# A change to a kernel

A Trainium2 kernel in raw Bass. Each change is traced through the code before it is run; then its result is given, and at the end why.

## The kernel

This version passes the check below. Parts that the changes do not touch are left out, as marked.

~~~python
from contextlib import ExitStack, contextmanager
import concourse.bass as bass
from concourse import mybir
F32 = mybir.dt.float32
F16 = mybir.dt.float16
BF16 = mybir.dt.bfloat16
I32 = mybir.dt.int32
ALU = mybir.AluOpType
ACT = mybir.ActivationFunctionType
AX = mybir.AxisListType
RMAX = bass.bass_isa.ReduceOp.max
P = 128
# ... lines 13 to 18 stand in the diff
CG = P // W
ROWS = CG * W
GB = ROWS // CG
BATCH = 7
# ... lines 23 to 25 left out
LEAK = 0.2
FAR = 1.0e6
def graph_layers(nc, x, src, dst, edge_type, W_msg, b_msg, edge_embed, W_ih, W_hh, b_ih, b_hh,
                 fc_weight, attn, eps, out):
    N, D = x.shape
# ... lines 31 to 33 left out
    NG = -(-E // (P * GROUP))
    TILES = NG * GROUP
    QN = QUAD * NODES
    NQ = -(-N // QN)
    NTL = NQ * QUAD
    SPANS = -(-N // P)
    NPAD = NTL * NODES
    MAXB = NG * SPANS
    KW = -(-(MAXB + 1) // P)
    GC = NG - 1
    CT = GC * GROUP
    CGN = CT // CG
    NBK = -(-CT // ROWS)
    CTX = NBK * P
    LO = P - NT
    HI = -(-N // LO)
    HW = HI * W
    PW = 3 * D + NT
    XROW = PW + 1
    WIDE = max(NPAD, NTL * D, HI * ROWS, 4 * CTX)
    assert CT == CGN * CG and CGN % 2 == 0 and (2 * CG) % RING == 0 and (2 * CG) % CB == 0
    assert N + P <= NPAD + 1 and HW <= 512 and PW <= 512 and NBK <= 16 and 3 * CTX <= NTL * D
    assert N * 2203 < 2 ** 24 and all(n * 2203 >> 18 == n // LO for n in range(N))
    rows = nc.dram_tensor("rows", [NPAD, 2 * D], F32).ap()
    parts = nc.dram_tensor("parts", [NPAD, 3 * D], BF16).ap()
    first_of = nc.dram_tensor("first_of", [1, P * KW], I32).ap()
# ... lines 60 to 65 stand in the diff
            return ctx.enter_context(nc.sbuf_tensor(name, shape, dt))
        def psum(name, shape, dt, ctx):
            return ctx.enter_context(nc.psum_tensor(name, shape, dt))
        def sem(name):
            return whole.enter_context(nc.semaphore(name))
        nodes = sb("nodes", [NODES, NTL, D], F32)
        work = sb("work", [P, WIDE], F32)
        sums = sb("sums", [P, max(NPAD, 4 * CTX)], F32)
        small_rows = sb("small_rows", [P, max(NPAD, HI * D)], F32)
        counts = small_rows[0:NT, :]
        src_tab = sb("src_tab", [P, TILES], I32)
        bodies_i = sb("bodies_i", [P, 1], I32)
        trips_i = sb("trips_i", [P, 1], I32)
        skip_i = sb("skip_i", [P, 1], I32)
        iota_f = sb("iota_f", [P, P], F32)
        ident = sb("ident", [P, P], F32)
        ident_b = sb("ident_b", [P, P], BF16)
# ... lines 83 to 94 left out
        dl = sb("dl", [P, GROUP], F32)
        idx = sb("idx", [P, NC, CHUNK], I32)
        chunk_begun = sem("chunk_begun")
        @contextmanager
        def every_body(eng):
            bodies = eng.value_load(bodies_i[0:1, 0:1], min_val=1, max_val=MAXB)
            with eng.Fori(0, bodies) as k:
                yield k
        def node_of(eng, k):
            return eng.value_load(first_of[:, bass.ds(k, 1)], min_val=0, max_val=N - 1)
        def column(eng, k):
            return eng.value_load(column_of[:, bass.ds(k, 1)], min_val=0, max_val=TILES - GROUP)
# ... lines 107 to 114 left out
        with ExitStack() as ph:
# ... lines 116 to 187 left out
            turned = sem("turned0")
# ... lines 189 to 209 left out
            with nc.Block() as block:
                @block.sync
                def _(sp):
# ... lines 213 to 230 left out
                    for tab_i, edges in ((dst_i, dst), (src_tab, src), (type_i, edge_type)):
# ... lines 232 to 235 left out
                        at = full * P * GROUP
# ... lines 237 to 260 left out
                def _(pool):
# ... lines 262 to 287 left out
                def _(act):
# ... lines 289 to 330 left out
                def _(pe):
                    def turn(what):
                        for b in range(NBK):
                            t = pe.transpose(in_banks(b), what[:, b, :], ident[0:ROWS, 0:ROWS])
                        t.then_inc(turned, 1)
# ... lines 336 to 349 left out
                    for g in range(GB):
                        mm = pe.matmul(small_ps[0:ROWS, 256 + g * NBK:256 + (g + 1) * NBK],
# ... lines 352 to 361 left out
                def _(dve):
# ... lines 363 to 525 left out
        with layer0 as ph:
# ... lines 527 to 529 left out
            now = sb("now", [P, 2, 3, CG], F32, ph)
# ... lines 531 to 543 left out
            at_now = sb("at_now", [P, 1], I32, ph)
# ... lines 545 to 560 left out
            body_in = sem("body_in")
            body_begun = sem("body_begun")
# ... lines 563 to 578 left out
            with nc.Block() as block:
                @block.sync
                def _(sp):
# ... lines 582 to 590 left out
                    with every_left(sp) as k:
                        at_body = sp.snap(body, min_val=0, max_val=P * KW - 1)
                        col = column(sp, at_body)
# ... lines 594 to 611 left out
                def _(pool):
                    pool.memset(nodes[:, ft:NTL, :], 0.0).then_inc(nodes_set, 1)
                    pool.memset(sums[:, 0:NPAD], 0.0).then_inc(zeroed0, 1)
                    pool.memset(counts[:, 0:NPAD], 0.0).then_inc(zeroed0, 1)
                    with every_left(pool) as k:
                        for c in range(NC):
                            pool.wait_ge(idx_in[c], 16 * k + 16)
                            pool.sem_inc(chunk_begun, 1)
                            for i in range(CHUNK):
                                pool.indirect_dma_start(
                                    got[:, c, i, :], None, x,
                                    bass.IndirectOffsetOnAxis(ap=idx[:, c, i:i + 1], axis=0)
                                ).then_inc(gathered[c], 16)
                @block.vector
                def _(dve):
# ... lines 627 to 639 left out
                    def base_of(g):
                        return dve.value_load(base_i[:].rearrange("o b g -> o (b g)")[:, bass.ds(g, 1)],
                                              min_val=0, max_val=N - 1)
                    def make_pair(k, first):
                        for h in range(2):
# ... lines 645 to 648 left out
                            at = None if first else base_of(g - 2)
# ... lines 650 to 682 left out
                    with every_left(dve) as k:
# ... lines 684 to 687 left out
                        at = dve.value_load(at_now[0:1, 0:1], min_val=0, max_val=N - 1)
# ... lines 689 to 711 left out
                def _(act):
# ... lines 713 to 746 left out
                def _(pe):
                    def apply(g, h, b0, b1):
                        for b in range(b0, b1):
                            mm = pe.matmul(span_ps[0:ROWS, h, 0:PW], cols_sb[:, h, b, :], x_parts[:, b, 0:PW],
# ... lines 751 to 791 left out
                    with every_left(pe) as k:
                        for c in range(NC):
# ... lines 794 to 797 left out
                            for i in range(CHUNK):
# ... lines 799 to 801 left out
                                mm = pe.matmul(sum_ps[:, 0:P], got[:, c, i, :], hot[:, c % 2, i, :],
                                               start=(n == 0), stop=(n == GROUP - 1))
                            mm.then_inc(summed, 1)
        with ExitStack() as ph:
            msg = sb("msg", [P, QN], F32, ph)
            r_s = sb("r_s", [P, QN], F32, ph)
# ... lines 808 to 827 left out
            with nc.Block() as block:
                @block.tensor
                def _(pe):
# ... lines 831 to 854 left out
                def _(act):
# ... lines 856 to 861 left out
                    with act.Fori(0, NQ) as q:
# ... lines 863 to 866 left out
                        act.activation(r_s[:], r_ps[:, 0:QN], ACT.Sigmoid, bias=brz[:, 0:1]).then_inc(r_done, 1)
                        act.wait_ge(gates, 3 * q + 6)
                        act.wait_ge(y_done, 4 * q + 4)
                        act.activation(z_s[:], z_ps[:, 0:QN], ACT.Sigmoid, bias=brz[:, 1:2]).then_inc(z_done, 1)
                        act.wait_ge(pre_done, 2 * q + 4)
                        act.activation(n_s[:], t_s[:], ACT.Tanh, bias=bih[:, 2:3]).then_inc(n_done, 1)
                @block.vector
                def _(dve):
                    dve.sem_inc(pre_done, 2)
                    dve.sem_inc(y_done, 4)
                    with dve.Fori(0, NQ) as q:
# ... lines 878 to 880 left out
                        dve.scalar_tensor_tensor(out=t_s[:], in0=h_ps[:, 0:QN], scalar=bhh[:, 2:3], in1=r_s[:],
                                                 op0=ALU.add, op1=ALU.mult).then_inc(pre_done, 1)
                        dve.wait_ge(pre_done, 2 * q + 3)
                        dve.tensor_tensor(t_s[:], t_s[:], i_ps[:, 0:QN], ALU.add).then_inc(pre_done, 1)
                        dve.wait_ge(n_done, q + 1)
                        dve.wait_ge(z_done, q + 2)
                        dve.tensor_tensor(d_s[:], work[:, cols], n_s[:], ALU.subtract).then_inc(y_done, 1)
                        dve.wait_ge(y_done, 4 * q + 5)
                        dve.tensor_tensor(d_s[:], d_s[:], z_s[:], ALU.mult).then_inc(y_done, 1)
                        dve.wait_ge(y_done, 4 * q + 6)
                        dve.tensor_tensor(d_s[:], d_s[:], n_s[:], ALU.add).then_inc(y_done, 1)
                        dve.wait_ge(y_done, 4 * q + 7)
                        dve.tensor_tensor(work[:, cols], work[:, cols], d_s[:], ALU.add).then_inc(y_done, 1)
        with ExitStack() as ph:
# ... lines 895 to 901 left out
            with nc.Block() as block:
                @block.tensor
                def _(pe):
                    for q in range(NQ):
                        pe.wait_ge(y_copied, q + 1)
                        for i in range(QUAD):
                            tile = q * QUAD + i
                            pe.matmul(deg_ps[:, tile:tile + 1], counts[:, tile * NODES:(tile + 1) * NODES],
                                      ones[0:NT, :], start=True, stop=True)
                            t = pe.transpose(y_ps[:, q % 2, i, :], work[:, tile * NODES:(tile + 1) * NODES], ident[:])
                        t.then_inc(y_turned, 1)
                @block.scalar
                def _(act):
                    act.sem_inc(y_copied, 2)
                    for q in range(NQ):
                        act.wait_ge(y_turned, q + 1)
                        act.copy(nodes[:, q * QUAD:(q + 1) * QUAD, :], y_ps[:, q % 2, :, :]).then_inc(y_copied, 1)
                    act.wait_ge(spread, 1)
                    act.activation(rstd[:], rstd[:], ACT.Sqrt).then_inc(spread, 1)
                @block.vector
                def _(dve):
                    for q in range(NQ):
                        dve.wait_ge(y_copied, q + 3)
                        if q:
                            dve.wait_ge(aggr_done, QUAD * q)
                        for i in range(QUAD):
                            dve.bn_stats(stats[:, i, :], nodes[:, q * QUAD + i, :]).then_inc(stats_done, 1)
                        for i in range(QUAD):
                            dve.wait_ge(stats_done, QUAD * q + i + 1)
                            dve.bn_aggr(moments[:, q * QUAD + i, :], stats[:, i, :]).then_inc(aggr_done, 1)
                    dve.wait_ge(aggr_done, NTL)
                    dve.tensor_scalar(rstd[:], moments[:, :, 1], LN_EPS, None, ALU.add).then_inc(spread, 1)
                    dve.tensor_scalar(rdeg[:], deg_ps[:, 0:NTL], 1.0, None, ALU.max).then_inc(stats_done, 1)
                    dve.wait_ge(stats_done, NTL + 1)
# ... lines 936 to 943 stand in the diff
                    for b in range(2):
                        quad(h, b)
            if NQ % 2:
                quad(NQ // 2, 0)
        proj = work[0:NODES, 0:NTL * D].rearrange("p (t f) -> p t f", f=D)
        with ExitStack() as ph:
# ... lines 950 to 955 stand in the diff
            f_turned = sem("f_turned")
            f_copied = sem("f_copied")
            p_done = sem("p_done")
            p_copied = sem("p_copied")
# ... lines 960 to 966 stand in the diff
            with nc.Block() as block:
# ... lines 968 to 973 stand in the diff
                                                  rstd[:, t:t + 1], ALU.subtract, ALU.mult).then_inc(normed, 1)
                        if q >= 2:
                            n = q - 2
                            b, pr = n % 2, proj[:, n * QUAD:(n + 1) * QUAD, :]
                            dve.wait_ge(p_copied, n + 3)
                            dve.tensor_tensor(rest[:, b, :, :], pr, split[:, b, :, 0, :], ALU.subtract
                                              ).then_inc(cut, 1)
                            dve.wait_ge(cut, 3 * n + 1)
                            dve.tensor_copy(split[:, b, :, 1, :], rest[:, b, :, :]).then_inc(cut, 1)
                            dve.wait_ge(cut, 3 * n + 2)
                            dve.tensor_tensor(split[:, b, :, 2, :], rest[:, b, :, :], split[:, b, :, 1, :],
                                              ALU.subtract).then_inc(cut, 1)
                @block.tensor
                def _(pe):
# ... lines 988 to 993 stand in the diff
                            t = pe.transpose(f_ps[:, b, i * NODES:(i + 1) * NODES],
                                             nodes[:, q * QUAD + i, :],
                                             ident[0:NODES, 0:NODES])
# ... lines 997 to 999 left out
                        for i in range(QUAD):
                            mm = pe.matmul(p_ps[:, b, i, :], f_s[:, b, i * NODES:(i + 1) * NODES], wT[:, 1, :],
                                           start=True, stop=True)
                        mm.then_inc(p_done, 1)
                @block.scalar
                def _(act):
                    act.sem_inc(f_copied, 2)
                    act.sem_inc(p_copied, 2)
                    def copy_quad(h, b):
                        q = h * 2 + b
                        act.wait_ge(f_turned, q + 1)
                        act.wait_ge(p_done, q + 1)
                        act.copy(f_s[:, b, :], f_ps[:, b, 0:QN]).then_inc(f_copied, 1)
                        act.wait_ge(p_done, q + 3)
                        act.copy(proj[:, bass.ds(q * QUAD, QUAD), :], p_ps[:, b, :, :])
# ... lines 1015 to 1024 stand in the diff
                        q = h * 2 + b
                        t = bass.ds(q * QUAD, QUAD)
                        sp.wait_ge(normed, QUAD * q + QUAD)
                        sp.dma_start(rows_q[:, t, D:2 * D], nodes[:, t, :]).then_inc(feat_out, 16)
                        sp.wait_ge(p_copied, q + 3)
                        sp.dma_start(rows_q[:, t, 0:D], proj[:, t, :]).then_inc(proj_out, 16)
# ... lines 1031 to 1252 stand in the diff
            m_turned = sem("m_turned")
            steps = sem("steps")
            spread = sem("spread1")
# ... lines 1256 to 1259 left out
            HERE = NTL * 3 // 4 // QUAD * QUAD + QUAD if NQ > 4 else NTL
            def normalise(eng, tiles, done):
                for t in tiles:
                    eng.tensor_scalar(nodes[:, t, :], nodes[:, t, :], moments[:, t, 0:1], rstd[:, t:t + 1],
                                      ALU.subtract, ALU.mult).then_inc(done, 1)
            with nc.Block() as block:
                @block.tensor
                def _(pe):
                    for q in range(NQ):
                        if q >= 2:
                            pe.wait_ge(steps, S * (q - 2) + 2)
                        for i in range(QUAD):
                            tile = q * QUAD + i
                            t = pe.transpose(m_ps[:, q % 2, i, :], sums[:, tile * NODES:(tile + 1) * NODES], ident[:])
                        t.then_inc(m_turned, 1)
                @block.scalar
                def _(act):
                    act.wait_ge(spread, 1)
                    act.activation(rstd[:], rstd[:], ACT.Sqrt).then_inc(spread, 1)
                @block.vector
                def _(dve):
                    dve.sem_inc(steps, 1)
                    for q in range(NQ):
# ... lines 1283 to 1285 left out
                        dve.tensor_tensor(mean_s[:], m_ps[:, q % 2, :, :],
                                          rdeg[:, t].unsqueeze(2).to_broadcast([NODES, QUAD, D]), ALU.mult
                                          ).then_inc(steps, 1)
                        dve.wait_ge(steps, S * q + 2)
                        dve.scalar_tensor_tensor(out=nodes[:, t, :], in0=nodes[:, t, :], scalar=c_x[:],
                                                 in1=mean_s[:], op0=ALU.mult, op1=ALU.add).then_inc(steps, 1)
# ... lines 1292 to 1297 left out
                    dve.wait_ge(steps, S * NQ + 1)
                    dve.tensor_scalar(rstd[:], moments[:, :, 1], LN_EPS, None, ALU.add).then_inc(spread, 1)
# ... lines 1300 to 1302 left out
                    dve.sem_inc(spread, 1)
                    normalise(dve, range(0, HERE), finished)
                @block.gpsimd
                def _(pool):
                    pool.wait_ge(spread, 4)
                    normalise(pool, range(HERE, NTL), finished_pool)
                @block.sync
                def _(sp):
                    n = 0
                    starts = sorted(range(0, ft, 4), key=lambda t: t - (HERE if t >= HERE else 0))
                    for at in starts:
                        m = min(4, ft - at)
                        if at >= HERE:
                            sp.wait_ge(finished_pool, at - HERE + m)
                        else:
                            sp.wait_ge(finished, at + m)
                        sp.dma_start(out[at * NODES:(at + m) * NODES, :].rearrange("(t p) f -> p t f", p=NODES),
                                     nodes[:, at:at + m, :]).then_inc(stored, 16)
# ... lines 1321 to 1346 left out
~~~

## The check

Each version is built for the chip and then run in the instruction-level simulator with its race detector on. The run must end, and the outputs must be finite and agree with the reference within bounds. A version can fail by a data race, a semaphore race, a deadlock, NaN or inf, wrong values, a read of memory that it has not written, or a refusal by the build. The simulator fills memory that was never written with NaN and refuses most reads of bytes that still belong to an earlier tile.

## Change 1, to the kernel above

~~~diff
--- before.py
+++ after.py
@@ -13,6 +13,12 @@
 CHUNK = 7
 NC = 4
 GROUP = CHUNK * NC
+STEP = 4
+NS = GROUP // STEP
+EXPAND = 5
+TURN = 6
+HALF = 3
+REST = 1800
 NODES = P
 QUAD = 4
 W = 6
@@ -60,6 +66,8 @@
     column_of = nc.dram_tensor("column_of", [1, P * KW], I32).ap()
     first_row = nc.dram_tensor("first_row", [1, P * KW], F32).ap()
     dst_rows = nc.dram_tensor("dst_rows", [P, TILES], F32).ap()
+    NBT = -(-TILES // P)
+    dst_row = nc.dram_tensor("dst_row", [1, NBT * P * P], F32).ap()
     dst_left = nc.dram_tensor("dst_left", [TILES, P], F32).ap()
     with ExitStack() as whole:
         def sb(name, shape, dt, ctx=whole):
@@ -936,8 +944,6 @@
                     dve.reciprocal(rdeg[:], rdeg[:])
                     dve.wait_ge(spread, 2)
                     dve.reciprocal(rstd[:], rstd[:])
-        first_f = sb("first_f", [P, P * KW], F32)
-        dst_f = sb("dst_f", [P, TILES], F32)
         def each_quad(eng, quad):
             if NQ > 1:
                 with eng.Fori(0, NQ // 2) as h:
@@ -950,6 +956,14 @@
             f_s = sb("f_s", [P, 2, QN], F32, ph)
             rest = sb("rest", [NODES, 2, QUAD, D], F32, ph)
             split = sb("split", [NODES, 2, QUAD, 3, D], BF16, ph)
+            dst_f = sb("dst_f", [P, TILES], F32, ph)
+            d_row = sums[:, 0:NBT * P].rearrange("p (b e) -> p b e", e=P)
+            d_ps = psum("d_ps", [P, NBT, P], F32, ph)
+            d_in = sem("d_in")
+            d_turned = sem("d_turned")
+            d_copied = sem("d_copied")
+            d_out = sem("d_out")
+            full_b, last_m = TILES // P, TILES % P
             f_ps = psum("f_ps", [P, 2, 512], F32, ph)
             p_ps = psum("p_ps", [NODES, 2, QUAD, D], F32, ph)
             normed = sem("normed")
@@ -960,7 +974,6 @@
             cut = sem("cut")
             feat_out = sem("feat_out")
             proj_out = sem("proj_out")
-            first_in = sem("first_in")
             parts_out = [sem(f"parts_out{b}") for b in range(2)]
             rows_q = rows[0:NTL * NODES, :].rearrange("(t p) f -> p t f", p=NODES)
             parts_q = parts[0:NTL * NODES, :].rearrange("(t p) (s f) -> p t s f", p=NODES, s=3)
@@ -968,6 +981,12 @@
                 @block.vector
                 def _(dve):
                     for q in range(NQ + 2):
+                        if q == min(4, NQ):
+                            dve.wait_ge(d_turned, 1)
+                            if last_m:
+                                dve.tensor_copy(d_row[0:last_m, full_b, :], d_ps[0:last_m, full_b, :]
+                                                ).then_inc(d_copied, 1)
+                            dve.tensor_copy(d_row[:, 0:full_b, :], d_ps[:, 0:full_b, :]).then_inc(d_copied, 1)
                         if q < NQ:
                             for t in range(q * QUAD, (q + 1) * QUAD):
                                 dve.tensor_scalar(nodes[:, t, :], nodes[:, t, :], moments[:, t, 0:1],
@@ -988,6 +1007,12 @@
                     pe.sem_inc(p_done, 2)
                     for q in range(NQ):
                         b = q % 2
+                        if q == min(2, NQ - 1):
+                            pe.wait_ge(d_in, 16)
+                            for j in range(NBT):
+                                m = min(P, TILES - j * P)
+                                t = pe.transpose(d_ps[0:m, j, :], dst_f[:, j * P:j * P + m], ident[:])
+                            t.then_inc(d_turned, 1)
                         pe.wait_ge(normed, QUAD * q + QUAD)
                         pe.wait_ge(f_copied, q + 1)
                         for i in range(QUAD):
@@ -1015,10 +1040,19 @@
                         act.wait_ge(parts_out[b], 16 * h + 16)
                         act.copy(split[:, b, :, 0, :], p_ps[:, b, :, :]).then_inc(p_copied, 1)
                     each_quad(act, copy_quad)
+                @block.gpsimd
+                def _(pool):
+                    pool.wait_ge(d_copied, 1 + (last_m > 0))
+                    pool.dma_start(dst_row[:, 0:full_b * P * P].rearrange("o (b p e) -> p (o b) e", p=P, e=P),
+                                   d_row[:, 0:full_b, :]).then_inc(d_out, 16)
+                    if last_m:
+                        pool.dma_start(dst_row[:, full_b * P * P:full_b * P * P + last_m * P]
+                                       .rearrange("o (p e) -> (o p) e", e=P), d_row[0:last_m, full_b, :]
+                                       ).then_inc(d_out, 16)
+                    pool.wait_ge(d_out, 16 * (1 + (last_m > 0)))
                 @block.sync
                 def _(sp):
-                    sp.dma_start(first_f[:], first_row.to_broadcast([P, P * KW])).then_inc(first_in, 16)
-                    sp.dma_start(dst_f[:], dst_rows).then_inc(first_in, 16)
+                    sp.dma_start(dst_f[:], dst_rows).then_inc(d_in, 16)
                     for b in range(2):
                         sp.sem_inc(parts_out[b], 16)
                     def store_quad(h, b):
@@ -1031,222 +1065,286 @@
                         sp.wait_ge(cut, 3 * q + 3)
                         sp.dma_start(parts_q[:, t, :, :], split[:, b, :, :, :]).then_inc(parts_out[b], 16)
                     each_quad(sp, store_quad)
-                    sp.wait_ge(first_in, 32)
                     sp.wait_ge(feat_out, 16 * NQ)
                     sp.wait_ge(proj_out, 16 * NQ)
                     for b in range(2):
                         sp.wait_ge(parts_out[b], 16 * ((NQ + 1 - b) // 2) + 16)
         with ExitStack() as ph:
-            got = sb("got1", [P, NC, CHUNK, 2 * D], F32, ph)
-            hot = sb("hot1", [P, NC, CHUNK, P], BF16, ph)
-            hot_t = sb("hot_t", [P, 2, CHUNK, P], BF16, ph)
-            whot = sb("whot", [P, 2, CHUNK, P], F32, ph)
-            win_in = sb("win_in", [P, 3, D], BF16, ph)
-            win = sb("win", [P, 3, D], BF16, ph)
-            s_s = sb("s_s", [P, CHUNK, D], F32, ph)
-            l_s = sb("l_s", [P, CHUNK, D], F32, ph)
-            pr_s = sb("pr_s", [P, CHUNK, D], F32, ph)
-            q_s = sb("q_s", [P, NC, CHUNK], F32, ph)
-            e_s = sb("e_s", [P, NC, CHUNK], F32, ph)
-            gate_s = sb("gate_s", [P, NC, CHUNK], F32, ph)
-            eg_s = sb("eg_s", [P, NC, CHUNK], F32, ph)
-            w_s = sb("w_s", [P, NC, CHUNK], F32, ph)
-            hot_ps = psum("hot_ps", [P, 2, 1024], BF16, ph)
-            er_ps = psum("er_ps", [P, 2, 1024], F32, ph)
+            got = sb("got1", [P, NS, STEP, 2 * D], F32, ph)
+            whot = sb("whot", [P, NS, STEP, P], F32, ph)
+            hot_t = sb("hot_t", [P, NS, STEP * P], BF16, ph)
+            dst_b = work[:, 0:NS * STEP * P].rearrange("p (c e) -> p c e", c=NS)
+            apart1 = sb("apart1", [P, STEP * P], BF16, ph)
+            idx1 = sb("idx1", [P, NS, STEP], I32, ph)
+            win = sb("win", [P, 2, 3, D], BF16, ph)
+            dl_in = sb("dl_in", [P, GROUP], F32, ph)
+            first_dl = sb("first_dl", [P, 1], F32, ph)
+            first_t = sb("first_t", [P, 1], F32, ph)
+            at_now = sb("at_now1", [P, 1], I32, ph)
+            less = sb("less", [P, 1], F32, ph)
+            pos = sb("pos", [P, 1], F32, ph)
+            one1 = sb("one1", [P, 1], F32, ph)
+            l_s = sb("l_s", [P, STEP, D], F32, ph)
+            r_s = sb("r_s1", [P, STEP, D], F32, ph)
+            pr_s = sb("pr_s", [P, STEP, D], F32, ph)
+            q_s = sb("q_s", [P, NS, STEP], F32, ph)
+            e_s = sb("e_s", [P, NS, STEP], F32, ph)
+            gate_s = sb("gate_s", [P, NS, STEP], F32, ph)
+            eg_s = sb("eg_s", [P, NS, STEP], F32, ph)
+            w_s = sb("w_s", [P, NS, STEP], F32, ph)
+            er_ps = psum("er_ps", [P, NS, STEP * D], F32, ph)
             sum_ps = psum("sum_ps1", [P, 512], F32, ph)
-            idx_in = [sem(f"idx_in1_{c}") for c in range(NC)]
-            gathered = [sem(f"gathered1_{c}") for c in range(NC)]
-            win_loaded = sem("win_loaded")
-            win_copied = sem("win_copied")
-            dl_done = sem("dl_done1")
+            idx_in = [sem(f"idx_in1_{c}") for c in range(NS)]
+            gathered = [sem(f"gathered1_{c}") for c in range(NS)]
+            dst_in = [sem(f"dst_in1_{c}") for c in range(NS)]
+            first_in = sem("first_in")
+            body_in = sem("body_in1")
+            win_in = [sem(f"win_in{h}") for h in range(2)]
+            less_done = sem("less_done")
+            apart_done = sem("apart_done1")
             hot_done = sem("hot_done1")
-            turned = sem("turned")
-            hot_copied = sem("hot_copied")
             er_done = sem("er_done")
+            q_done = sem("q_done")
+            gate_done = sem("gate_done")
             s_done = sem("s_done")
-            q_done = sem("q_done")
+            leaked = sem("leaked")
             l_done = sem("l_done")
             e_done = sem("e_done")
-            gate_done = sem("gate_done")
             eg_done = sem("eg_done")
             w_done = sem("w_done")
+            dl_done = sem("dl_done1")
             whot_done = sem("whot_done")
             summed = sem("summed1")
             zeros_set = sem("zeros_set")
-            added = sem("added1")
+            added = [sem(f"added1_{h}") for h in range(2)]
+            rested = sem("rested")
+            body_begun = sem("body_begun1")
+            LATE = 2
             with nc.Block() as block:
                 @block.sync
                 def _(sp):
-                    sp.dma_start(win_in[:].rearrange("p s f -> p (s f)"), parts[bass.ds(node_of(sp, 0), P), :]
-                                 ).then_inc(win_loaded, 16)
-                    first_col = column(sp, 0)
-                    for c in range(NC):
-                        sp.dma_start(idx[:, c, :], src_tab[:, bass.ds(first_col + c * CHUNK, CHUNK)]
-                                     ).then_inc(idx_in[c], 16)
+                    def load_first(k):
+                        sp.dma_start(first_t[:], first_row[:, bass.ds(k, 1)].to_broadcast([P, 1])).then_inc(first_in, 16)
+                    def load_dst(c, col):
+                        sp.dma_start(dst_b[:, c, :],
+                                     dst_row[:, bass.ds(col * P + c * STEP * P, STEP * P)].to_broadcast([P, STEP * P])
+                                     ).then_inc(dst_in[c], 16)
+                    def load_idx(c, col):
+                        sp.dma_start(idx1[:, c, :], src_tab[:, bass.ds(col + c * STEP, STEP)]).then_inc(idx_in[c], 16)
+                    def load_window(h, at):
+                        sp.dma_start(win[:, h, :, :].rearrange("p s f -> p (s f)"), parts[bass.ds(at, P), :]
+                                     ).then_inc(win_in[h], 16)
+                    col = column(sp, 0)
+                    load_first(0)
+                    for c in range(NS):
+                        load_idx(c, col)
+                        load_dst(c, col)
+                    at_first = node_of(sp, 0)
+                    for h in range(2):
+                        load_window(h, at_first)
                     with every_body(sp) as k:
-                        at = node_of(sp, k + 1)
-                        col = column(sp, k + 1)
-                        sp.wait_ge(win_copied, k + 1)
-                        sp.dma_start(win_in[:].rearrange("p s f -> p (s f)"), parts[bass.ds(at, P), :]
-                                     ).then_inc(win_loaded, 16)
-                        for c in range(NC):
-                            sp.wait_ge(gathered[c], 16 * CHUNK * k + 16 * CHUNK)
-                            sp.dma_start(idx[:, c, :], src_tab[:, bass.ds(col + c * CHUNK, CHUNK)]
-                                         ).then_inc(idx_in[c], 16)
+                        sp.wait_ge(less_done, k + 1)
+                        sp.sem_inc(body_begun, 1)
+                        load_first(k + 1)
+                        col = column(sp, k)
+                        sp.wait_ge(dl_done, k + 1)
+                        sp.sem_inc(body_begun, 1)
+                        sp.dma_start(dl_in[:], dst_rows[:, bass.ds(col, GROUP)]).then_inc(body_in, 16)
+                        sp.dma_start(first_dl[:], first_row[:, bass.ds(k, 1)].to_broadcast([P, 1])).then_inc(body_in, 16)
+                        sp.dma_start(at_now[0:1, 0:1], first_of[:, bass.ds(k, 1)]).then_inc(body_in, 16)
+                        col_next = column(sp, k + 1)
+                        at_next = node_of(sp, k + 1)
+                        for c in range(NS):
+                            if c in (0, HALF + 1):
+                                sp.wait_ge(er_done, NS * k + (HALF if c == 0 else NS) + 1)
+                                sp.sem_inc(body_begun, 1)
+                                load_window(c > 0, at_next)
+                            sp.wait_ge(apart_done, NS * k + c + 1)
+                            sp.sem_inc(body_begun, 1)
+                            load_dst(c, col_next)
+                            sp.wait_ge(gathered[c], 16 * STEP * k + 16 * STEP)
+                            sp.sem_inc(body_begun, 1)
+                            load_idx(c, col_next)
+                        sp.sem_inc(body_begun, 1)
+                    bodies = sp.value_load(bodies_i[0:1, 0:1], min_val=1, max_val=MAXB)
+                    sp.wait_ge(first_in, bodies * 16 + 16)
+                    for h in range(2):
+                        sp.wait_ge(win_in[h], bodies * 16 + 16)
+                    for c in range(NS):
+                        sp.wait_ge(dst_in[c], bodies * 16 + 16)
+                        sp.wait_ge(idx_in[c], bodies * 16 + 16)
+                    sp.sem_inc(body_begun, 1)
                 @block.gpsimd
                 def _(pool):
+                    pool.sem_inc(rested, 1)
                     with every_body(pool) as k:
-                        for c in range(NC):
+                        for c in range(NS):
                             pool.wait_ge(idx_in[c], 16 * k + 16)
                             pool.sem_inc(chunk_begun, 1)
-                            pool.wait_ge(summed, NC * k + c + 1)
+                            pool.wait_ge(summed, NS * k + c + 1)
                             pool.sem_inc(chunk_begun, 1)
-                            for i in range(CHUNK):
+                            for i in range(STEP):
                                 pool.indirect_dma_start(
                                     got[:, c, i, :], None, rows,
-                                    bass.IndirectOffsetOnAxis(ap=idx[:, c, i:i + 1], axis=0)
+                                    bass.IndirectOffsetOnAxis(ap=idx1[:, c, i:i + 1], axis=0)
                                 ).then_inc(gathered[c], 16)
+                            if c in (HALF - 1, NS - 2):
+                                pool.wait_ge(rested, 2 * k + 1 + (c > HALF))
+                                pool.sem_inc(chunk_begun, 1)
+                                pool.memset(small_rows[:, 0:REST], 0.0).then_inc(rested, 1)
                 @block.vector
                 def _(dve):
-                    def relative(k, col):
-                        dve.tensor_scalar(dl[:], dst_f[:, bass.ds(col, GROUP)],
-                                          first_f[:, bass.ds(k, 1)], None, ALU.subtract).then_inc(dl_done, 1)
-                    def one_hot(c, k):
-                        dve.wait_ge(whot_done, NC * k + c + 1)
-                        dve.tensor_tensor(
-                            hot[:, c, :, :],
-                            iota_f[:].unsqueeze(1).to_broadcast([P, CHUNK, P]),
-                            dl[:, c * CHUNK:(c + 1) * CHUNK].unsqueeze(2).to_broadcast([P, CHUNK, P]),
-                            ALU.is_equal).then_inc(hot_done, 1)
-                    def add_body(at, k):
-                        dve.wait_ge(summed, NC * k + NC)
+                    def weigh(c, n):
+                        dve.wait_ge(w_done, n + 2)
+                        dve.wait_ge(summed, n + 1)
+                        for i in range(STEP):
+                            at = c * STEP + i
+                            m = dve.tensor_scalar(whot[:, c, i, :], iota_f[:], dl[:, at:at + 1], w_s[:, c, i:i + 1],
+                                                  ALU.is_equal, ALU.mult)
+                        m.then_inc(whot_done, 1)
+                    def add_half(h, at, k):
+                        dve.wait_ge(summed, NS * k + (NS if h else HALF))
+                        dve.wait_ge(added[1 - h], k + h)
                         dve.tensor_tensor(sums[:, bass.ds(at, P)], sums[:, bass.ds(at, P)],
-                                          sum_ps[:, 0:P], ALU.add).then_inc(added, 1)
-                    dve.memset(got[:, NC - 1, :, D:2 * D], 0.0).then_inc(zeros_set, 1)
-                    dve.memset(whot[:, 1, :, :], 0.0).then_inc(zeros_set, 1)
+                                          sum_ps[:, h * P:h * P + P], ALU.add).then_inc(added[h], 1)
+                    dve.memset(got[:, NS - LATE:NS, :, D:2 * D], 0.0).then_inc(zeros_set, 1)
+                    dve.memset(whot[:, NS - LATE:NS, :, :], 0.0).then_inc(zeros_set, 1)
                     dve.memset(sums[:, 0:NPAD], 0.0).then_inc(zeros_set, 1)
-                    relative(0, column(dve, 0))
+                    dve.memset(w_s[:, NS - 1, :], 0.0).then_inc(zeros_set, 1)
+                    dve.memset(one1[:], 1.0).then_inc(zeros_set, 1)
+                    dve.tensor_tensor_reduce(pr_s[:, 0, :], ident[:], iota_f[:], -1.0, 0.0,
+                                             ALU.mult, ALU.add, pos[:]).then_inc(zeros_set, 1)
+                    dve.memset(dl[:], -1.0).then_inc(dl_done, 1)
+                    dve.wait_ge(zeros_set, 6)
                     dve.wait_ge(dl_done, 1)
-                    one_hot(0, 0)
-                    one_hot(1, 0)
-                    one_hot(2, 0)
-                    dve.wait_ge(zeros_set, 3)
-                    dve.sem_inc(q_done, 2)
-                    before = dve.alloc_register("before")
+                    dve.sem_inc(w_done, 1)
+                    dve.sem_inc(whot_done, 1)
+                    dve.sem_inc(l_done, LATE)
+                    before, now = dve.alloc_register("before"), dve.alloc_register("now")
                     dve.reg_mov(before, 0)
+                    dve.reg_mov(now, 0)
                     with every_body(dve) as k:
-                        for c in range(NC):
-                            n = NC * k + c
+                        for c in range(NS):
+                            n = NS * k + c
                             el = got[:, c, :, 0:D]
-                            er = er_ps[:, c % 2, 0:CHUNK * D].rearrange("p (i f) -> p i f", f=D)
-                            dve.wait_ge(gathered[c], 16 * CHUNK * k + 16 * CHUNK)
-                            dve.wait_ge(er_done, n + NC + 1)
-                            dve.tensor_tensor(s_s[:], el, er, ALU.add).then_inc(s_done, 1)
-                            for i in range(CHUNK):
+                            er = er_ps[:, c, :].rearrange("p (i f) -> p i f", f=D)
+                            dve.wait_ge(gathered[c], 16 * STEP * k + 16 * STEP)
+                            dve.wait_ge(er_done, n + 2)
+                            for i in range(STEP):
                                 mm = dve.tensor_tensor_reduce(pr_s[:, i, :], el[:, i, :], er[:, i, :], 1.0, 0.0,
                                                               ALU.mult, ALU.add, q_s[:, c, i:i + 1])
                             mm.then_inc(q_done, 1)
-                            dve.wait_ge(s_done, n + 1)
-                            dve.scalar_tensor_tensor(out=l_s[:], in0=s_s[:], scalar=LEAK, in1=s_s[:],
-                                                     op0=ALU.mult, op1=ALU.max).then_inc(l_done, 1)
+                            dve.wait_ge(q_done, n + 1)
+                            dve.tensor_tensor(er, el, er, ALU.add).then_inc(s_done, 1)
                             if c == 1:
-                                col = column(dve, k + 1)
-                                dve.wait_ge(hot_done, NC * k + NC)
-                                relative(k + 1, col)
+                                dve.wait_ge(body_in, 48 * k + 48)
+                                dve.wait_ge(whot_done, n + 1)
+                                dve.sem_inc(body_begun, 1)
+                                dve.reg_mov(now, dve.value_load(at_now[0:1, 0:1], min_val=0, max_val=N - 1))
+                                dve.tensor_scalar(dl[:], dl_in[:], first_dl[:], None, ALU.subtract
+                                                  ).then_inc(dl_done, 1)
                                 dve.wait_ge(dl_done, k + 2)
-                            one_hot((c + 3) % NC, k + (c + 3) // NC)
-                            dve.wait_ge(l_done, n + 1)
-                            for i in range(CHUNK):
+                            weigh((c - 1) % NS, n - 1)
+                            if c == 1:
+                                add_half(0, dve.snap(before, min_val=0, max_val=N - 1), k)
+                            if c == HALF + 1:
+                                add_half(1, dve.snap(before, min_val=0, max_val=N - 1), k)
+                                dve.reg_mov(before, now)
+                            dve.wait_ge(leaked, n + 1)
+                            dve.tensor_tensor(l_s[:], r_s[:], er, ALU.max).then_inc(l_done, 1)
+                            dve.wait_ge(l_done, n + 1 + LATE)
+                            for i in range(STEP):
                                 mm = dve.tensor_tensor_reduce(l_s[:, i, :], l_s[:, i, :], a_all[:], 1.0, 0.0,
                                                               ALU.mult, ALU.add, e_s[:, c, i:i + 1])
                             mm.then_inc(e_done, 1)
-                            if c == 0:
-                                add_body(dve.snap(before, min_val=0, max_val=N - 1), k)
-                                dve.reg_mov(before, node_of(dve, k))
                             dve.wait_ge(gate_done, n + 1)
                             dve.wait_ge(e_done, n + 1)
                             dve.tensor_tensor(eg_s[:, c, :], e_s[:, c, :], gate_s[:, c, :], ALU.mult
                                               ).then_inc(eg_done, 1)
-                    add_body(dve.snap(before, min_val=0, max_val=N - 1),
-                             dve.value_load(bodies_i[0:1, 0:1], min_val=1, max_val=MAXB))
+                    bodies = dve.value_load(bodies_i[0:1, 0:1], min_val=1, max_val=MAXB)
+                    weigh(NS - 1, bodies * NS - 1)
+                    for h in range(2):
+                        add_half(h, dve.snap(before, min_val=0, max_val=N - 1), bodies)
                 @block.scalar
                 def _(act):
-                    def copy_hot(c, k):
-                        n = NC * k + c
-                        act.wait_ge(turned, n + 1)
-                        act.wait_ge(er_done, n + NC - 1)
-                        act.copy(hot_t[:, c % 2, :, :],
-                                 hot_ps[:, c % 2, 0:CHUNK * P].rearrange("p (i e) -> p i e", e=P)
-                                 ).then_inc(hot_copied, 1)
-                    def copy_window(k):
-                        act.wait_ge(win_loaded, 16 * k + 16)
-                        act.wait_ge(er_done, NC * k + NC)
-                        act.copy(win[:], win_in[:]).then_inc(win_copied, 1)
-                    act.sem_inc(hot_copied, 2)
-                    act.sem_inc(whot_done, NC)
-                    copy_window(0)
-                    copy_hot(0, 0)
-                    copy_hot(1, 0)
+                    def match(c, k):
+                        m = NS * k + c
+                        act.wait_ge(dst_in[c], 16 * k + 16)
+                        act.wait_ge(less_done, k + 1)
+                        act.wait_ge(hot_done, m + 1)
+                        act.activation(apart1[:], dst_b[:, c, :], ACT.Abs, bias=less[:]).then_inc(apart_done, 1)
+                        act.wait_ge(apart_done, m + 1)
+                        act.wait_ge(er_done, m - TURN + 1)
+                        act.activation(hot_t[:, c, :], apart1[:], ACT.Relu, scale=-1.0, bias=one1[:]
+                                       ).then_inc(hot_done, 1)
+                    def offset(k):
+                        act.wait_ge(first_in, 16 * k + 16)
+                        act.wait_ge(apart_done, NS * k)
+                        act.activation(less[:], first_t[:], ACT.Identity, scale=-1.0, bias=pos[:]).then_inc(less_done, 1)
+                    act.sem_inc(hot_done, 1)
+                    act.wait_ge(zeros_set, 6)
+                    act.wait_ge(first_in, 16)
+                    act.activation(less[:], first_t[:], ACT.Identity, scale=-1.0, bias=pos[:]).then_inc(less_done, 1)
+                    for c in range(TURN):
+                        act.wait_ge(dst_in[c], 16)
+                        act.wait_ge(less_done, 1)
+                        act.wait_ge(hot_done, c + 1)
+                        act.activation(apart1[:], dst_b[:, c, :], ACT.Abs, bias=less[:]).then_inc(apart_done, 1)
+                        act.wait_ge(apart_done, c + 1)
+                        act.activation(hot_t[:, c, :], apart1[:], ACT.Relu, scale=-1.0, bias=one1[:]
+                                       ).then_inc(hot_done, 1)
                     with every_body(act) as k:
-                        for c in range(NC):
-                            n = NC * k + c
-                            act.wait_ge(q_done, n + 3)
+                        for c in range(NS):
+                            n = NS * k + c
+                            act.wait_ge(q_done, n + 1)
                             act.activation(gate_s[:, c, :], q_s[:, c, :], ACT.Sigmoid).then_inc(gate_done, 1)
-                            copy_hot((c + 2) % NC, k + (c + 2) // NC)
+                            act.wait_ge(s_done, n + 1)
+                            act.activation(r_s[:], er_ps[:, c, :].rearrange("p (i f) -> p i f", f=D), ACT.Copy,
+                                           scale=LEAK).then_inc(leaked, 1)
+                            if c == 1:
+                                offset(k + 1)
+                            match((c + TURN) % NS, k + (c + TURN) // NS)
                             act.wait_ge(eg_done, n + 1)
                             act.activation(w_s[:, c, :], eg_s[:, c, :], ACT.Sigmoid).then_inc(w_done, 1)
-                            act.wait_ge(w_done, n + 1)
-                            act.wait_ge(summed, n + NC - 1)
-                            for i in range(CHUNK):
-                                m = act.activation(whot[:, c % 2, i, :], hot[:, c, i, :], ACT.Copy,
-                                                   scale=w_s[:, c, i:i + 1])
-                            m.then_inc(whot_done, 1)
-                            if c == NC - 2:
-                                copy_window(k + 1)
                 @block.tensor
                 def _(pe):
-                    def turn(c, k):
-                        n = NC * k + c
-                        pe.wait_ge(hot_done, n + 1)
-                        pe.wait_ge(hot_copied, n + 1)
-                        for i in range(CHUNK):
-                            t = pe.transpose(hot_ps[:, c % 2, i * P:(i + 1) * P], hot[:, c, i, :], ident_b[:])
-                        t.then_inc(turned, 1)
-                    def sum_rows(c):
-                        for i in range(CHUNK):
-                            mm = pe.matmul(sum_ps[:, 0:P], got[:, c, i, D:2 * D], whot[:, c % 2, i, :],
-                                           start=(c == 0 and i == 0), stop=(c == NC - 1 and i == CHUNK - 1))
+                    def expand(c, k):
+                        m = NS * k + c
+                        if c in (0, HALF):
+                            pe.wait_ge(win_in[c > 0], 16 * k + 16)
+                        pe.wait_ge(hot_done, m + 2)
+                        for i in range(STEP):
+                            for part in range(3):
+                                mm = pe.matmul(er_ps[:, c, i * D:(i + 1) * D], hot_t[:, c, i * P:(i + 1) * P],
+                                               win[:, int(c >= HALF), part, :], start=(part == 0), stop=(part == 2))
+                        mm.then_inc(er_done, 1)
+                    def sum_rows(c, n):
+                        pe.wait_ge(whot_done, n + 3)
+                        for i in range(STEP):
+                            h = int(c >= HALF)
+                            mm = pe.matmul(sum_ps[:, h * P:h * P + P], got[:, c, i, D:2 * D], whot[:, c, i, :],
+                                           start=(c in (0, HALF) and i == 0),
+                                           stop=(c in (HALF - 1, NS - 1) and i == STEP - 1))
                         mm.then_inc(summed, 1)
-                    pe.sem_inc(er_done, NC)
-                    pe.sem_inc(summed, NC - 1)
-                    def expand(c, k):
-                        n = NC * k + c
-                        if c == 0:
-                            pe.wait_ge(win_copied, k + 1)
-                        pe.wait_ge(hot_copied, n + 3)
-                        pe.wait_ge(q_done, n + 1)
-                        for i in range(CHUNK):
-                            for part in range(3):
-                                mm = pe.matmul(er_ps[:, c % 2, i * D:(i + 1) * D], hot_t[:, c % 2, i, :],
-                                               win[:, part, :], start=(part == 0), stop=(part == 2))
-                        mm.then_inc(er_done, 1)
-                    turn(0, 0)
-                    turn(1, 0)
-                    pe.wait_ge(zeros_set, 3)
-                    pe.matmul(sum_ps[:, 0:P], got[:, NC - 1, 0, D:2 * D], whot[:, 1, 0, :], start=True, stop=False)
-                    expand(0, 0)
+                    pe.sem_inc(er_done, 1)
+                    pe.sem_inc(summed, NS - LATE)
+                    pe.wait_ge(zeros_set, 6)
+                    for h in range(2):
+                        pe.matmul(sum_ps[:, h * P:h * P + P], got[:, NS - LATE, 0, D:2 * D],
+                                  whot[:, NS - LATE, 0, :], start=True, stop=(h == 0))
+                    for c in range(EXPAND):
+                        expand(c, 0)
                     with every_body(pe) as k:
-                        for c in range(NC):
-                            n = NC * k + c
-                            expand((c + 1) % NC, k + (c + 1) // NC)
-                            turn((c + 2) % NC, k + (c + 2) // NC)
-                            if c == 1:
-                                pe.wait_ge(added, k + 1)
-                            pe.wait_ge(whot_done, n + NC)
-                            sum_rows((c - 1) % NC)
+                        for c in range(NS):
+                            n = NS * k + c
+                            if c in (LATE, LATE + HALF):
+                                pe.wait_ge(added[c > LATE], k + 1)
+                            sum_rows((c - LATE) % NS, n - LATE)
+                            pe.wait_ge(l_done, n + 1)
+                            expand((c + EXPAND) % NS, k + (c + EXPAND) // NS)
                     bodies = pe.value_load(bodies_i[0:1, 0:1], min_val=1, max_val=MAXB)
-                    pe.wait_ge(whot_done, bodies * NC + NC)
-                    sum_rows(NC - 1)
+                    for c in range(NS - LATE, NS):
+                        sum_rows(c, bodies * NS - NS + c)
         with ExitStack() as ph:
             mean_s = sb("mean_s", [NODES, QUAD, D], F32, ph)
             m_ps = psum("m_ps", [NODES, 2, QUAD, D], F32, ph)
~~~

### Trace

1. Hunks in order.
 - Constants: STEP=4, NS=28/4=7, EXPAND=5, TURN=6, HALF=3, REST=1800.
 - DRAM `dst_row`. The outer `first_f` and `dst_f` go, and `dst_f` moves into the projection phase.
 - Projection phase: `d_row` (in `sums`), `d_ps`, and semaphores `d_in`, `d_turned`, `d_copied`, `d_out`. A DVE copy, PE transposes and a gpsimd store are added.
 - Edge phase: rewritten around seven chunks. `er_ps` is [P,7,4·D], `sum_ps` has two column halves, and `dst_b` lies in `work`.

2. PSUM. The PE transposes `sums` [P,128] with `ident` into D columns, so D=128. `er_ps` has 4·128·4 = 2048 B per chunk, which is 7 banks, one per chunk. `sum_ps` takes the eighth. This fits eight banks exactly. In SBUF `hot1` (7168 B) leaves, `whot` and `hot_t` grow by 7168 and 3584, three scratch tiles shrink by 1536 each, and the outer tables go. Growth is small. The size of `d_ps` depends on E, which is not printed.

3. `dst_row`. `dst_f` columns j·P.. are transposed to `d_ps[0:m, j, :]`, so tile j·P+p lies on partition p. The store writes (b p e), hence address tile·128+e. `load_dst` reads `col * P + c * STEP * P`, and its largest end is TILES·128. Who finishes the store first? `pool.wait_ge(d_out, 16 * (1 + (last_m > 0)))` stands before the block ends. DVE copies only the rows written, after `d_turned`. The later `dve.memset(sums...)` follows in the next block.

4. One-hot by ACT. `pos` = -p from the reduce with scale -1; `less` = pos-first. Abs gives |dst-first-p|, and Relu(1-that) is 1 exactly at a match. Bf16 rounding of large distances leaves them above 1. `zeros_set` has six increments (five memsets and the reduce), and all waits use 6.

5. `hot_t`, `apart1`. `hot_done` starts at 1 and match m makes it m+2. Match m waits m+1, so the previous Relu has read `apart1`. `er_done` starts at 1 and expand m makes it m+2. Overwriting `hot_t[c]` needs expand m-7, value m-5, and `m - TURN + 1` = m-5. Exact. `offset(k+1)` runs at n=7k+1 and waits `apart_done` 7(k+1): 6 before the loop plus matches at n=0..7k total 7k+7. That is met without a cycle.

6. `er_ps`. `l_done` starts at 2 and chunk n makes it n+3. Expand m runs at n=m-5 after `l_done` ≥ m-4, which is chunk m-7. All readers of that bank (dot, add, ACT scale, max) precede it. Can PE write the bank that DVE is using? In chunk n, l_done is at most n+2 before its max, so PE reaches m=n+6 at most, another bank. DVE waits `leaked` before reading again, so ACT and DVE do not meet there either.

7. Summation. `summed` starts at 5. Sum m runs at n=m+2, making m+8. Gather of chunk c in body k waits 7k+c+1, which is m=7(k-1)+c. Correct: body 0, c=5 waits 6, after the first dummy sum. `whot_done` starts at 1 and weigh m makes m+3, the value sum m waits. Weigh(-1) uses zero `w_s` and dl=-1. Overwriting `whot[c]` waits summed n+1, meaning n-7. Last: weigh(7B-1) makes 7B+2, and the final sum of c=6 waits 7B-1+3.

8. Accumulation bits. Each `start` clears the whole bank, as the Trainium skill's PSUM page says. Does starting half 1 spoil half 0? PE runs chunks 0–2 to their stop, then 3–6, never mixed. The prelude opens half 0 (closed at once), then half 1, which dummy chunks 5 and 6 continue. No group is reopened after a clear.

9. `add_half`. Half 0 of body k-1 ends at m=7k-5, giving 7k+3, the value waited. Half 1 ends at 7k-1, giving 7k+7. PE restarts a half only after `added` reaches k+1, at n=7k+2 and 7k+5. `before` becomes `now` after the second add. The two adds wait for each other's counter, so overlapping windows of `sums` are ordered.

10. Can DVE read half 0 while PE writes half 1 in the same bank? The Trainium skill's PSUM page says such accesses collide even at disjoint columns. At n=7k+1 the add waits only for m=7k-5; no semaphore states that m=7k-1 has finished. The bytes are disjoint. On the schedule, sum 7k-1 was enabled by weigh 7k-1 in DVE's chunk 7k. Before the add DVE still does a max, two sets of reductions, an add, ACT round trips and weigh 7k. The next sum, 7k, is held by `added[0]`. At c=4 the picture repeats: sum 7k+2 was enabled one chunk earlier, and 7k+3 is held by `added[1]`. An overlap needs PE to lag by most of a chunk. This stays the open risk, with no semaphore closing it.

11. Sync order. Body k waits less_done k+1 (set at act n=7k-6) and dl_done k+1 (DVE n=7k-6). Window 0 waits er_done 7k+4, expand 7k+2; window 1 waits 7k+8, expand 7k+6, at PE n=7k+1. PE needs window 1 of body k+1 only at n=7k+5. ACT needs `dst_b[0]` of k+1 at n=7k+1, loaded after er_done 7k+4. `idx1` reloads wait for the chunk's four gathers. No cycle shows.

12. `dl`. The rewrite at c=1 waits whot_done 7k+2, which is weigh 7k-1, the last user of the old values. `body_in` reaches 48k+48 only when all three loads land; the next loads wait for that `dl_done`.

13. Mixed increments: `w_done` is raised by DVE once and by ACT. ACT's first follows `eg_done` 1, after DVE's own wait for 1, so that wait has one source. `rested` runs 1, 2k+2, 2k+3, all on gpsimd. Its memset clears `small_rows`, whose counts were consumed when `rdeg` was formed.

14. Operands: the DVE add writes fp32 to PSUM with one PSUM input; gpsimd touches SBUF only; weigh has two fp32 pointer scalars. All are legal.

15. Weighing: every count matches its producer, and prologue and tail agree. The riskiest access is the add from a half of `sum_ps` beside sums into the other half. Bytes are disjoint, and `pe.wait_ge(added[c > LATE], k + 1)` holds off PE's next write to the half being read, while the preceding one was released a chunk earlier. The forecast is a pass, with a bank conflict as the main alternative.

Verdict before the run: it passes the check (chance of passing: 67 in 100).

### Result

The version failed with a data race.

~~~text
PsumBankConflict: PSUM bank conflict (core 0): DVE READ(sum_ps1) and the earlier PE WRITE(sum_ps1) both use PSUM bank 7, partitions 0-31, and nothing orders them: the earlier instruction is PE instruction #6498 and engine DVE is only synchronized with PE instructions through #6442.
Prior Instruction I-4332 :  PE Matmult out=[dt.float32@sum_ps1_set+128:[[512, 128], [1, 128]]] in=[dt.float32@whot_set+3456:[[3584, 128], [1, 128]], dt.float32@got1_set+7040:[[7168, 128], [1, 128]]] start_tensor_calc=False stop_tensor_calc=True tile_size=(128, 128) tile_position=(0, 0)  update:S[summed1]++1
Current Instruction I-3805 : DVE TensorTensor out=[dt.float32@sums_set:R[DVE_tmp_3808][[6656, 128], [1, 128]]] in=[dt.float32@sums_set:R[DVE_tmp_3808][[6656, 128], [1, 128]], dt.float32@sum_ps1_set:[[512, 128], [1, 128]]] op=AluOpType.add  update:S[added1_0]++1
~~~

## Trying a fix

Step 10 found this: DVE's `added1_0` add reads `sum_ps1` columns 0-127 while PE #6498, chunk 6's last matmul, writes columns 128-255 of bank 7; DVE knows PE only through #6442. Each add must await the bank's last released sum; the tail has no further one.

~~~diff
--- before.py
+++ after.py
@@ -1203,6 +1203,6 @@
                                                   ALU.is_equal, ALU.mult)
                         m.then_inc(whot_done, 1)
-                    def add_half(h, at, k):
-                        dve.wait_ge(summed, NS * k + (NS if h else HALF))
+                    def add_half(h, at, k, more=0):
+                        dve.wait_ge(summed, NS * k + (NS + more))
                         dve.wait_ge(added[1 - h], k + h)
                         dve.tensor_tensor(sums[:, bass.ds(at, P)], sums[:, bass.ds(at, P)],
@@ -1249,5 +1249,5 @@
                                 add_half(0, dve.snap(before, min_val=0, max_val=N - 1), k)
                             if c == HALF + 1:
-                                add_half(1, dve.snap(before, min_val=0, max_val=N - 1), k)
+                                add_half(1, dve.snap(before, min_val=0, max_val=N - 1), k, HALF)
                                 dve.reg_mov(before, now)
                             dve.wait_ge(leaked, n + 1)
~~~

Half 0 now waits for 7k+7, sum 7k-1; half 1 in the loop waits for 7k+10, sum 7k+2. PE's next sums are held by `added`, so the bank is quiet during each add. DVE has already issued weigh 7k-1 or 7k+2, so no cycle appears, and both tail adds need only 7B+7, which arrives. Space is unchanged. The main remaining risk is a second fault hidden behind this early stop. Chance of passing: 79 in 100.

The patched version passed the check.

The pass confirms that the new `summed` counts order both adds in the loop and both in the tail, without a deadlock; the patched version was not run on a chip. The patch cures the fault and keeps both halves. It gives up only an overlap that the bank rule forbids: DVE reading one half while PE still writes the other. The half-1 hunk mends a place that the message did not show, and no run tested it alone.

## Why change 1 failed

The rule comes from the Trainium skill's PSUM page: PE and DVE must be kept apart per bank and 32-partition quadrant, and disjoint columns do not help. Before the change one accumulator was guarded on both sides: `dve.wait_ge(summed, NC * k + NC)` covered the last sum, and `pe.wait_ge(added, k + 1)` held the next one.

A chip would be exposed too: the skill page measures `PSUM_COLLISION` and wrong reads when such accesses overlap, disjoint columns included. Whether they overlap in time here was not run.

The trace in hindsight. Step 10 found the exact pair and wrote "no semaphore states that m=7k-1 has finished", then set it aside because "An overlap needs PE to lag by most of a chunk". It let likely timing count as order. The check asks whether anything orders the accesses, and step 9's figures, 7k+3 waited against the 7k+7 that sum 7k-1 makes, answered that before the run.

The timing argument also fails at the tail. Step 15 says the preceding write "was released a chunk earlier", but there `weigh(NS - 1, bodies * NS - 1)` releases sum 7B-1 and the half-0 add follows directly, in the failing version waiting only for 7B+3. Step 15 also relied on `pe.wait_ge(added[c > LATE], k + 1)`, which guards only the next write. In the patched version that same wait is enough on its side, because the raised `summed` count covers the write before it.

To carry over. When an accumulator is split into halves of one PSUM bank, so that one can be drained while the other fills, check that semaphores order each DVE read against every PE write to that bank and quadrant, including the tail. The same holds for reads and writes by any two of PE, ACT and DVE; expected timing is not order.
